# A change to a kernel

A Trainium2 kernel in raw Bass. Each change is traced through the code before it is run; then its result is given, and at the end why.

## The inputs

From the reference program:

~~~python
kernel_name = 'mk_decoder_preln_d1_seqx_r4_79a0c9'
~~~

The reference program's inputs, by name, type and shape:

~~~text
x: float32 [4, 512, 512]
itok_BxS_13_99985: int32 [4, 512]
ctx_2048: float32 [4, 512, 512]
L0_attn_w_gate: float32 [2816, 512]
L0_attn_g_gate: float32 [512]
L0_attn_w_down: float32 [512, 1408]
L0_attn_g_down: float32 [1408]
L0_ffn_gate_w: float32 [8, 512]
L0_ffn_w_gate: float32 [8, 512, 352]
L0_ffn_w_up: float32 [8, 512, 352]
L0_ffn_w_down: float32 [8, 352, 512]
L0_ffn_sw_gate: float32 [512, 704]
L0_ffn_sw_up: float32 [512, 704]
L0_ffn_sw_down: float32 [704, 512]
~~~

## The kernel

This version passes the check below. Parts that the changes do not touch are left out, as marked.

~~~python
from collections import namedtuple
from contextlib import ExitStack
import numpy as np
import concourse.bass as bass
import concourse.mybir as mybir
F32, F16, BF16 = mybir.dt.float32, mybir.dt.float16, mybir.dt.bfloat16
I32 = mybir.dt.int32
ALU = mybir.AluOpType
ACT = mybir.ActivationFunctionType
AX = mybir.AxisListType
P = 128
D = 512
KD = D // P
N = 2048
T = N // P
IA = 1408
KI = IA // P
CW = 352
HALVES = 2
CA = IA // CW
E_B, E_C = 4, 8
J_B = T + E_B - 1
# ... lines 23 to 25 left out
IC = 352
ICP = 384
IS = 704
SHARES = IS // IC
SLOT = KD * 2 * IC + (ICP // P) * D
LOADS_PER_SLOT = 4
CHUNK = SLOT // LOADS_PER_SLOT
SLOTS = SHARES + E_C
CHUNKS = SLOTS * LOADS_PER_SLOT
assert SHARES == 2 and CHUNK * LOADS_PER_SLOT == SLOT
# ... lines 36 to 46 stand in the diff
    todo = [(g, stage, *(span[0] if span else (0, count))) for g, stage, *span in stages]
    begin = min(g + lo for g, _, lo, _ in todo) if begin is None else begin
    end = max(g + hi for g, _, _, hi in todo) if end is None else end
    k_lo, k_hi = kind or (0, count)
    first = max(begin, max(g + max(lo, k_lo) + 2 for g, _, lo, _ in todo))
    turns = max(0, (min(end, min(g + min(hi, k_hi) for g, _, _, hi in todo)) - first) // 2)
    def straight(rounds):
        for r in rounds:
            for g, stage, lo, hi in todo:
                if lo <= r - g < hi:
                    stage(Step(r - g, (r - g) % 2, (r - g) // 2, r - g))
    if turns == 0:
        straight(range(begin, end))
        return
    straight(range(begin, first))
    with engine.Fori(0, turns) as i:
        for c in range(2):
            for g, stage, _, _ in todo:
                t = first + c - g
                stage(Step(i * 2 + t, t % 2, i + t // 2, t))
    straight(range(first + 2 * turns, end))
def routed(s):
    return R0 <= s.first < R1
def shared_part(s):
    k = s.first - (0 if s.first < R0 else J_C)
    return s.h + (k // SHARES - s.first // 2), k % SHARES
def results_before(s):
    if routed(s):
        return s.t - (R0 - R0 // SHARES)
    return shared_part(s)[0] + (0 if s.first < R0 else J_C)
def rows_slot(s):
    return s.u if routed(s) else (s.first - shared_part(s)[1]) % 2
# ... lines 79 to 84 stand in the diff
    engine.wait_ge(sem, (t - (back - 1)) * per)
def build(nc, x, tok, wgate, wdown, ggate, gdown, ctxt, gatew, wmoe, out):
    ctx = ExitStack()
    with ctx:
        def sb(name, shape, dt):
            return ctx.enter_context(nc.sbuf_tensor(name, shape, dt))
        def sem(name):
            return ctx.enter_context(nc.semaphore(name))
        def two(name):
            return [sem(f"{name}{i}") for i in range(2)]
        def dram(name, shape, dt):
            return nc.dram_tensor(name, shape, dt, kind="Internal").ap()
        x1_d, x2_d = (dram(n, (N, D), F32) for n in ("x1_d", "x2_d"))
        hB_d, hC_d = (dram(n, (N, 2 * D), F16) for n in ("hB_d", "hC_d"))
        yB_d = dram("yB_d", (J_B * P, D), F32)
        yC_d = dram("yC_d", (J_C * P, D), F32)
        x3_d = dram("x3_d", (N, D), F32)
        w_hi = sb("w_hi", [P, SLOTS * SLOT], F16)
        w_lo = sb("w_lo", [P, SLOTS * SLOT], F16)
        class Carver:
            def __init__(self, tensor, slot, slots):
                self.flat, self.at, self.end = tensor, slot * SLOT, (slot + slots) * SLOT
            def take(self, n, dt):
                words = n * (2 if dt == F32 else 1)
                view = self.flat[:, self.at:self.at + words]
                self.at += words
                assert self.at <= self.end
                return view if dt == F16 else view.bitcast(dt)
        stage_hi, stage_lo = Carver(w_hi, 0, 4), Carver(w_lo, 0, 4)
        OG = 2 * IA
        wg32 = [stage_hi.take(OG, F32) for _ in range(3)] + [stage_lo.take(OG, F32)]
        wd32 = stage_lo.take(KI * D, F32)
        tern_hi, tern_lo = Carver(w_hi, 4, 2), Carver(w_lo, 4, 2)
        wgT = [tern_hi.take(OG, BF16) for _ in range(3)] + [tern_lo.take(OG, BF16)]
        wdT = tern_lo.take(KI * D, BF16)
        a6h, a6l, a9h, a9l = Carver(w_hi, 6, 1), Carver(w_lo, 6, 1), Carver(w_hi, 9, 1), Carver(w_lo, 9, 1)
# ... lines 121 to 127 left out
        ah, al = Carver(w_hi, 0, 4), Carver(w_lo, 0, 4)
# ... lines 129 to 137 left out
        c_hi, c_lo = Carver(w_hi, 7, 2).take(E_B * KD * D, F16), Carver(w_lo, 7, 2).take(E_B * KD * D, F16)
        b9h = Carver(w_hi, 9, 1)
        bs = [b9h.take(D, F32) for _ in range(2)]
        bpT = [b9h.take(2 * D, F16).rearrange("p (a n) -> p a n", a=2) for _ in range(2)]
        s9h, s9l = Carver(w_hi, 9, 1), Carver(w_lo, 9, 1)
# ... lines 143 to 146 left out
        rowsS = [s9l.take(2 * D, F16) for _ in range(2)]
        fh, fl = Carver(w_hi, SHARES, 2), Carver(w_lo, SHARES, 2)
        xF = [fh.take(D, F32) for _ in range(4)]
        yF = [[fl.take(D, F32) for _ in range(4)] for _ in range(2)]
        wstage = [sb(f"wstage{i}", [P, CHUNK], F32) for i in range(2)]
# ... lines 152 to 199 left out
        selR = [sb(f"selR{i}", [P, P], F16) for i in range(SELS)]
        selJ = [sb(f"selJ{i}", [P, J_C], F16) for i in range(SELS)]
        jF = sb("jF", [P, J_C], F32)
        invB, invC = sb("invB", [P, J_B], I32), sb("invC", [P, J_C], I32)
        expB, expC = sb("expB", [P, J_B], I32), sb("expC", [P, J_C], I32)
# ... lines 205 to 211 left out
        def bank(b, n=512, at=0):
            return banks[:, b, at:at + n]
# ... lines 214 to 241 left out
        w_in, whi_done, wlo_done = two("w_in"), sem("whi_done"), sem("wlo_done")
# ... lines 243 to 247 left out
        s_h, s_hi, s_lo, s_x2out, s_hout = sem("s_h"), sem("s_hi"), sem("s_lo"), two("s_x2out"), two("s_hout")
        s_T, s_ev, s_lg, s_lgev = sem("s_T"), sem("s_ev"), sem("s_lg"), sem("s_lgev")
        pad_done = sem("pad_done")
        exp_done = sem("exp_done")
        c_idx, c_shared, c_rows, c_T, c_ev = sem("c_idx"), two("c_shared"), two("c_rows"), sem("c_T"), sem("c_ev")
# ... lines 253 to 257 left out
        CTX = 2 * D
# ... lines 259 to 262 left out
        def tiles(ap, t):
            return ap[bass.ds(t * P, P), :]
        def alone(engine, name, s, value):
            engine.wait_ge(s, value)
            engine.sem_inc(passed[name], 1)
        def slot_9_free(engine):
            engine.wait_ge(s_lg, T)
            engine.wait_ge(s_hi, T)
            engine.wait_ge(s_lo, T)
            for u in range(2):
# ... lines 273 to 280 stand in the diff
            sp.dma_start(tokI[:], tok[:]).then_inc(tok_in, 16)
            sp.dma_start(gg, ggate.broadcast_to([P, D])).then_inc(gains_in, 16)
            sp.dma_start(gw32[:], gatew[:]).then_inc(gains_in, 16)
            for k in range(KD):
                sp.dma_start(wg32[k], wgate[:, k * OG:(k + 1) * OG]).then_inc(wg_in[k], 16)
                if k < 2:
                    sp.dma_start(xin[k], tiles(x, k)).then_inc(x_in[k], 16)
            sp.dma_start(wd32, wdown[:]).then_inc(wd_in, 16)
            def load_x(s):
                if isinstance(s.t, int) and s.t < 2:
# ... lines 291 to 294 left out
            def load_res(s):
                if isinstance(s.t, int) and s.t == 0:
# ... lines 297 to 299 left out
            def load_ctx(s):
                before(sp, ctx_lo, s.t, 2)
                sp.dma_start(wstage[s.u][:, 0:CTX], ctxt[:, bass.ds(s.t * CTX, CTX)]).then_inc(ctx_in[s.u], 16)
# ... lines 303 to 310 left out
            pipeline(sp, T, stages, end=-2)
            sp.wait_ge(tern_done, KD)
            sp.dma_start(gd, gdown.broadcast_to([P, IA])).then_inc(gd_in, 16)
            pipeline(sp, T, stages, begin=-2)
            def load_w(q, u, wait):
                if wait:
                    sp.wait_ge(wlo_done, q - 1)
                sp.dma_start(wstage[u][:], wmoe[bass.ds(q * P, P), :]).then_inc(w_in[u], 16)
            def b_load(s):
                if isinstance(s.t, int) and s.t < 2:
                    sp.wait_ge(ctx_lo, CTX_CHUNKS)
                load_w(s.t, s.u, not (isinstance(s.t, int) and s.t < 2))
# ... lines 323 to 329 stand in the diff
                sp.dma_start(xS[s.u], tiles(x1_d, s.t)).then_inc(s_x[s.u], 16)
            def s_storex2(s):
                sp.wait_ge(s_x2, s.t + 1)
                sp.dma_start(tiles(x2_d, s.t), xS[s.u]).then_inc(s_x2out[s.u], 16)
            def s_storeh(s):
                sp.wait_ge(s_hi, s.t + 1)
                sp.wait_ge(s_lo, s.t + 1)
                sp.dma_start(tiles(hC_d, s.t), rowsS[s.u]).then_inc(s_hout[s.u], 16)
            def s_stored(s):
# ... lines 339 to 345 stand in the diff
                    return
                if isinstance(s.t, int) and tile == 1:
                    sp.wait_ge(b_T, J_B)
                sp.wait_ge(c_T, results_before(s))
                sp.dma_start(rows[s.u][:], tiles(hC_d, tile)).then_inc(c_shared[s.u], 16)
            def c_sum_in(s):
                tile, half = shared_part(s)
                if half > 0:
                    return
                if isinstance(s.t, int) and s.t == 0:
                    sp.wait_ge(b_out[0], 16 * ((J_B + 1) // 2))
                if isinstance(s.t, int) and s.first == R1 + (R1 - J_C) % SHARES:
                    sp.wait_ge(c_out[0], 16 * ((J_C + 1) // 2))
                if not (isinstance(s.t, int) and s.t == 0):
                    alone(sp, "sp", sh_out, tile * 16)
                sp.dma_start(yrow[0][:], tiles(x2_d, tile)).then_inc(sh_x, 16)
            def c_store(s):
                if routed(s):
                    sp.wait_ge(c_yev, results_before(s) + 1)
                    sp.dma_start(tiles(yC_d, s.t - R0), yrow[s.u][:]).then_inc(c_out[s.u], 16)
                    return
                tile, half = shared_part(s)
                if half == SHARES - 1:
                    sp.wait_ge(c_yev, results_before(s) + 1)
                    sp.dma_start(tiles(x3_d, tile), yrow[0][:]).then_inc(sh_out, 16)
            sp.wait_ge(x1_out[0], 16 * HALF)
# ... lines 372 to 383 stand in the diff
                if isinstance(pair, int) and pair == 0:
                    sp.wait_ge(c_dn, R1)
                alone(sp, "sp", sh_out, (pair + 1) * 32)
                for i in range(2):
                    slot, t = odd * 2 + i, pair * 2 + i
                    if not (isinstance(pair, int) and pair < 2):
                        alone(sp, "sp", f_out[slot], turn * 16)
                    sp.dma_start(xF[slot], tiles(x3_d, t)).then_inc(f_x[slot], 16)
            def f_store(s):
                pair, odd, _ = output_pair(s)
                for i in range(2):
                    alone(sp, "sp", f_o, pair * 2 + (i + 1))
                    sp.dma_start(tiles(out, pair * 2 + i), xF[odd * 2 + i]).then_inc(f_out[odd * 2 + i], 16)
            pipeline(sp, TILES, [(-2, c_rows_in, shared_last), (1, f_load, (TILES - PAIRS, TILES - 1)), (1, c_store),
                                 (0, c_sum_in, shared_last), (1, f_load, (TILES - 1, TILES)), (2, f_store, last)], begin=R1 - 2)
# ... lines 399 to 401 left out
        def _(pool):
# ... lines 403 to 431 left out
            def gains(s, half):
                at = slice(half * IA // HALVES, (half + 1) * IA // HALVES)
# ... lines 434 to 436 left out
                if isinstance(s.t, int) and s.t == 0:
                    pool.wait_ge(gd_in, 16)
                pool.tensor_tensor(swg[s.u][:, at], sw[s.u][:, at], gd[:, at], ALU.mult).then_inc(swg_done, 1)
# ... lines 440 to 459 left out
            pipeline(pool, T, [(-2, small_x), (1, small_g), (3, small_b), (0, lambda s: gains(s, 0)),
                               (0, lambda s: gains(s, 1)), (3, h_lo)])
            def gather(s, order, done, index, inv, dst, table, t0=0):
                pool.tensor_copy(index[s.u][:], inv[:, bass.ds(s.t - t0, 1)]).then_inc(order, 1)
                alone(pool, "pool", order, s.t + (1 - t0))
                pool.indirect_dma_start(out=dst[s.u][:] if dst is rows else dst[s.u], out_offset=None, in_=table[:, :],
                                        in_offset=bass.IndirectOffsetOnAxis(ap=index[s.u][:], axis=0)).then_inc(done[s.u], 16)
# ... lines 467 to 469 left out
            def b_gather(s):
                if not (isinstance(s.t, int) and s.t < 2):
# ... lines 472 to 474 left out
            pipeline(pool, J_B, [(-1, b_gather)])
            for u in range(2):
                pool.wait_ge(b_out[u], 16 * ((J_B + 1 - u) // 2))
                pool.wait_ge(b_rows[u], 16 * ((J_B + 1 - u) // 2))
            def s_gather(s):
                if not (isinstance(s.t, int) and s.t < 2):
                    alone(pool, "pool", s_x2, s.t - 1)
                    alone(pool, "pool", s_y[s.u], s.h * 16)
                gather(s, s_idx, s_y, idx, posB, yS, yB_d)
# ... lines 484 to 490 stand in the diff
            pool.wait_ge(routeC, 1)
            def c_gather(s):
                alone(pool, "pool", c_T, results_before(s) - (0 if isinstance(s.t, int) and s.t == R0 else 1))
                if not (isinstance(s.t, int) and s.t < R0 + 2):
                    alone(pool, "pool", c_rows[s.u], (s.h - R0 // 2) * 16)
                gather(s, c_idx, c_rows, idx, invC, rows, hC_d, R0)
            pipeline(pool, TILES, [(-1, c_gather, (R0, R1))], kind=(R0, R1))
            for u in range(2):
                pool.wait_ge(c_out[u], 16 * ((J_C + 1 - u) // 2))
            def f_gather(s):
                pair, odd, turn = output_pair(s)
                for i in range(2):
                    slot, n = odd * 2 + i, pair * 2 + i
                    if not (isinstance(pair, int) and pair < 2):
                        alone(pool, "pool", f_o, n - 3)
                        alone(pool, "pool", f_y[slot], turn * 32)
                    for c in range(2):
                        pool.tensor_copy(idf[c][slot][:], posC[c][:, bass.ds(n, 1)]).then_inc(f_idx, 1)
                    alone(pool, "pool", f_idx, n * 2 + 2)
                    for c in range(2):
                        pool.indirect_dma_start(out=yF[c][slot], out_offset=None, in_=yC_d[:, :],
                                                in_offset=bass.IndirectOffsetOnAxis(ap=idf[c][slot][:], axis=0)).then_inc(f_y[slot], 16)
            pipeline(pool, TILES, [(1, f_gather, last)])
        @block.scalar
        def _(act):
# ... lines 516 to 521 left out
            act.activation(gw_hi[:], gw32[:], ACT.Copy, scale=SCALE_C).then_inc(gw_done, 1)
            def x_round(s):
# ... lines 524 to 526 left out
                act.activation(xmag[s.u], xcen[s.u], ACT.Copy, bias=MAGIC, scale=cx[s.u][:]).then_inc(x_mag, 1)
# ... lines 528 to 531 left out
            def silu(s, c):
# ... lines 533 to 535 left out
                if not (isinstance(s.t, int) and s.t == 0 and c < 2):
                    act.wait_ge(sw_done, s.t * CA + (c - 1))
                act.activation(sil[c % 2], bank(c % 2, CW), ACT.Silu, scale=dqx[s.u][:]).then_inc(sil_done, 1)
            def dequant_x(s):
                act.wait_ge(smA_s, (s.t + 1) * 3)
                before(act, sw_done, s.t, 2, CA)
                if isinstance(s.t, int) and s.t == 0:
                    act.wait_ge(silu_table, 1)
                act.activation(dqx[s.u][:], smA[s.u][:, 2:3], ACT.Copy, scale=wm127[:, 0:1]).then_inc(x_dq, 1)
            def dequant_g(s):
                act.wait_ge(smG_s, (s.t + 1) * 3)
                before(act, x1_done, s.t, 2)
                act.activation(dqg[s.u][:], smG[s.u][:, 2:3], ACT.Copy, scale=wm127[:, 1:2]).then_inc(g_dq, 1)
# ... lines 549 to 553 left out
            def d_round(s):
                act.wait_ge(g_small, s.t + 1)
                act.wait_ge(g_max, s.t + 1)
                act.activation(swg[s.u], swg[s.u], ACT.Copy, bias=MAGIC, scale=cg[s.u][:]).then_inc(d_mag, 1)
# ... lines 558 to 565 left out
            def ctx_split(s):
                act.wait_ge(ctx_in[s.u], (s.h + 1) * 16)
                at = bass.ds(s.t * CTX, CTX)
                act.activation(c_hi[:, at], wstage[s.u][:, 0:CTX], ACT.Copy, scale=SCALE_B).then_inc(ctx_hi, 1)
            act.wait_ge(means_done, 1)
            for k in range(KD):
                act.activation(wg32[k], wg32[k], ACT.Copy, bias=MAGIC, scale=winv[:, 0:1]).then_inc(round_done, 1)
            stages = [(0, lambda s: silu(s, 0)), (2, d_evac), (0, lambda s: silu(s, 1)), (1, square), (-1, dequant_x),
                      (-2, x_round), (0, lambda s: silu(s, 2)), (-1, x_evac), (1, dequant_g), (0, lambda s: silu(s, 3)),
                      (1, d_round), (3, h_hi), (CTX_LAG, ctx_split, ctx_span)]
            pipeline(act, T, stages, end=0)
            act.wait_ge(wd_in, 16)
            for half in range(2):
                at = slice(half * OG, (half + 1) * OG)
                act.activation(wdT[:, at], wd32[:, at], ACT.Abs, accum_out=asum[:, KD + half:KD + half + 1]).then_inc(abs_done, 1)
            pipeline(act, T, stages, begin=0, end=1)
            act.wait_ge(means_done, 2)
            for half in range(2):
# ... lines 584 to 592 stand in the diff
                act.copy(hT[s.u][:].rearrange("p a n -> p (a n)"), bank(0).bitcast(F16)).then_inc(b_ev, 1)
            def b_silu(s):
                act.wait_ge(b_t, s.t + 1)
                before(act, b_aT, s.t, 2)
                act.activation(bs[s.u], bank(1 + s.u), ACT.Silu, scale=1.0 / SCALE_B).then_inc(b_sil, 1)
            def b_split(s):
                act.wait_ge(b_aT, s.t + 1)
                before(act, b_y, s.t, 2)
                act.copy(bpT[s.u][:, 0, :], bank(3)).then_inc(b_hi, 1)
# ... lines 602 to 608 stand in the diff
                before(act, s_T, s.t, 2)
                if isinstance(s.t, int) and s.t == 2:
                    act.wait_ge(c_T, 1)
                act.copy(rowsS[s.u][:, 0:D], hS).then_inc(s_hi, 1)
            def s_evac(s):
                act.wait_ge(s_T, s.t + 1)
                before(act, s_lg, s.t, 1)
                act.copy(hTS.rearrange("p a n -> p (a n)"), bank(0).bitcast(F16)).then_inc(s_ev, 1)
# ... lines 617 to 625 stand in the diff
                act.wait_ge(c_T, results_before(s) + 1)
                if not (isinstance(s.t, int) and s.t == 0):
                    two_ago = routed(s) and not (isinstance(s.t, int) and s.t == R0)
                    act.wait_ge(c_gu, s.t - 1 if two_ago else s.t)
                act.copy(hT[s.u][:].rearrange("p a n -> p (a n)"), bank(0).bitcast(F16)).then_inc(c_ev, 1)
            def c_silu(s):
                act.wait_ge(c_gu, s.t + 1)
                before(act, c_pT, s.t, 1)
                act.activation(cs[:, 0:IC], bank(1 + s.u, IC), ACT.Silu, scale=1.0 / SCALE_C).then_inc(c_sil, 1)
            def c_split(s):
                act.wait_ge(c_pT, s.t + 1)
# ... lines 637 to 645 stand in the diff
            pipeline(act, TILES, beside_stages, begin=S_ROUNDS + 2, end=R0)
            pipeline(act, TILES, [(0, c_silu), (-1, c_evac), (0, c_split)], begin=R0, kind=(R0, R1))
        @block.vector
        def _(dve):
            r = [0]
            def step(ins):
                r[0] += 1
                ins.then_inc(route, 1)
                dve.wait_ge(route, r[0])
            def routing(experts, tiles_, chosen, inv, experts_of, pos, done, rank_sums, inv_sums, n_mm, n_inv, n_sel, beside):
                E = experts
                step(dve.memset(ohsum[:, 0, 0:E], 0.0))
                for t in range(T):
                    step(dve.tensor_tensor(ohsum[:, t + 1, 0:E], ohsum[:, t, 0:E], oh[:, t, 0:E], ALU.add))
# ... lines 660 to 676 left out
                for c, one in enumerate(chosen):
# ... lines 678 to 690 left out
                    for t in range(T):
                        n = c * T + t
                        if n >= SELS:
                            dve.wait_ge(inv_mm, n_inv + n - SELS + 1)
                        dve.tensor_scalar(selR[n % SELS][:], iotaF[:], rF[:, 3, t:t + 1], None, ALU.is_equal).then_inc(sel_done, 1)
                        dve.tensor_scalar(selJ[n % SELS][:, 0:tiles_], iotaF[:, 0:tiles_], rF[:, 2, t:t + 1], tokid[:, t:t + 1],
                                          ALU.is_equal, ALU.mult).then_inc(sel_done, 1)
                        if t % SELS == SELS - 1:
# ... lines 699 to 715 left out
            routing(E_B, J_B, oh12[:1], invB, expB, [posB], routeB, bank(6, (T + 1) * E_B), bank(7, J_B), 0, 0, 0, lambda: None)
# ... lines 717 to 723 left out
            def x_center(s):
                before(dve, x_mag, s.t, 2)
                dve.wait_ge(x_mom, s.t + 1)
                if isinstance(s.t, int) and s.t == 0:
# ... lines 728 to 789 left out
            def ctx_rest(s):
                dve.wait_ge(ctx_hi, s.t + 1)
                at = bass.ds(s.t * CTX, CTX)
                dve.scalar_tensor_tensor(out=c_lo[:, at], in0=wstage[s.u][:, 0:CTX], scalar=SCALE_B, in1=c_hi[:, at],
# ... lines 794 to 798 left out
            pipeline(dve, T, stages, end=-2)
            dve.wait_ge(gw_done, 1)
            dve.scalar_tensor_tensor(out=gw_lo[:], in0=gw32[:], scalar=SCALE_C, in1=gw_hi[:],
# ... lines 802 to 809 left out
                dve.wait_ge(round_done, n + 1)
                dve.tensor_scalar(dst, rounded, MAGIC, 1.0, ALU.subtract, ALU.min).then_inc(clip_done, 1)
                dve.wait_ge(clip_done, n + 1)
                dve.tensor_scalar(dst, dst, -1.0, None, ALU.max).then_inc(tern_done, 1)
            mean(0, KD, 128, OG * D)
            for k in range(KD):
                ternary(wgT[k], wg32[k], k)
            pipeline(dve, T, stages, begin=-2, end=1)
            mean(1, 2, 0, IA * D)
            for half in range(2):
# ... lines 820 to 829 stand in the diff
                dve.tensor_tensor(bs[s.u], bank(1 + s.u), bs[s.u], ALU.mult).then_inc(b_a, 1)
            def b_rest(s):
                dve.wait_ge(b_hi, s.t + 1)
                dve.tensor_tensor(bpT[s.u][:, 1, :], bank(3), bpT[s.u][:, 0, :], ALU.subtract).then_inc(b_lo, 1)
            def b_rows_out(s):
# ... lines 835 to 841 stand in the diff
                dve.scalar_tensor_tensor(out=xS[s.u], in0=yS[s.u], scalar=1.0 / SCALE_B ** 2, in1=xS[s.u],
                                         op0=ALU.mult, op1=ALU.add).then_inc(s_x2, 1)
                dve.wait_ge(s_x2, s.t + 1)
                before(dve, s_rs, s.t, 1)
                dve.bn_stats(stats1[:], xS[s.u]).then_inc(s_st, 1)
                alone(dve, "dve", s_st, s.t + 1)
                before(dve, s_h, s.t, 1)
                dve.sem_inc(passed["dve"], 1)
                dve.bn_aggr(mv1[:], stats1[:]).then_inc(s_mo, 1)
            def norm2(s):
                dve.wait_ge(s_rs, s.t + 1)
                before(dve, s_hi, s.t, 1)
                before(dve, s_lo, s.t, 1)
                dve.tensor_scalar(hS, xS[s.u], mv1[:, 0:1], rstd1[:], ALU.subtract, ALU.mult).then_inc(s_h, 1)
            def s_rest(s):
                dve.wait_ge(s_hi, s.t + 1)
                dve.tensor_tensor(rowsS[s.u][:, D:2 * D], hS, rowsS[s.u][:, 0:D], ALU.subtract).then_inc(s_lo, 1)
            def keep_logits(s):
                dve.wait_ge(s_lg, s.t + 1)
                dve.tensor_scalar(logits[:, bass.ds(s.t, 1), :].rearrange("p a e -> p (a e)"), bank(7, E_C),
                                  1.0 / SCALE_C, None, ALU.mult).then_inc(s_lgev, 1)
# ... lines 863 to 869 stand in the diff
            def c_rest(s):
                dve.wait_ge(c_hi_s, s.t + 1)
                dve.tensor_tensor(cpT[:, 1, :], bank(5, ICP), cpT[:, 0, :], ALU.subtract).then_inc(c_lo_s, 1)
            def c_rows_out(s):
                if not routed(s):
                    tile, half = shared_part(s)
                    if half == SHARES - 1:
                        dve.wait_ge(c_dn, s.t + 1)
                        dve.wait_ge(sh_x, (tile + 1) * 16)
                        dve.scalar_tensor_tensor(out=yrow[0][:], in0=bank(6), scalar=1.0 / SCALE_C ** 2, in1=yrow[0][:],
                                                 op0=ALU.mult, op1=ALU.add).then_inc(c_yev, 1)
                    return
                dve.wait_ge(c_dn, s.t + 1)
                if isinstance(s.t, int) and s.t == R0:
                    dve.wait_ge(sh_out, R0 // SHARES * 16)
                    dve.wait_ge(b_out[1], 16 * (J_B // 2))
                if not (isinstance(s.t, int) and s.t < R0 + 2):
                    dve.wait_ge(c_out[s.u], (s.h - R0 // 2) * 16)
# ... lines 888 to 896 stand in the diff
                pipeline(dve, TILES, beside_stages, begin=r, end=r + 1)
            dve.wait_ge(s_lgev, T)
            step(dve.tensor_copy(rt2[:], logits[:]))
            iota_e = iotaF[:, 0:E_C].rearrange("p (a e) -> p a e", a=1).broadcast_to([P, T, E_C])
            def over_e(ap):
                return ap.rearrange("p (t a) -> p t a", a=1).broadcast_to([P, T, E_C])
            for c in range(2):
                step(dve.tensor_reduce(m12[:, c, :], rt2[:], AX.X, ALU.max))
                step(dve.tensor_tensor(oh12[c][:], rt2[:], over_e(m12[:, c, :]), ALU.not_equal))
# ... lines 906 to 914 left out
            dve.sem_inc(exp_done, 1)
            step(dve.tensor_tensor(oh[:], oh12[0][:], oh12[1][:], ALU.add))
            beside()
            routing(E_C, J_C, oh12, invC, expC, posC, routeC, bank(7, (T + 1) * E_C), bank(7, J_C, 256), 2, T, 2 * T, beside)
            dve.wait_ge(exp_done, 2)
            step(dve.tensor_reduce(wsum[:], rt[:], AX.X, ALU.add))
            step(dve.reciprocal(wsum[:], wsum[:]))
            step(dve.tensor_scalar(wsum[:], wsum[:], 1.0 / SCALE_C ** 2, None, ALU.mult))
            for c in range(2):
                step(dve.tensor_tensor(rt2[:], oh12[c][:], rt[:], ALU.mult))
                step(dve.tensor_reduce(posF[:], rt2[:], AX.X, ALU.add))
                step(dve.tensor_tensor(wtop[c][:], posF[:], wsum[:], ALU.mult))
            pipeline(dve, TILES, beside_stages, begin=next(rounds_beside), end=R0)
            pipeline(dve, TILES, [(0, c_prod), (0, c_rest), (1, c_rows_out)], begin=R0, end=R1 + 2, kind=(R0, R1))
            def f_sum(s, i):
                pair, odd, turn = output_pair(s)
                slot, n = odd * 2 + i, pair * 2 + i
                terms = ((yF[0][slot], wtop[0][:, bass.ds(n, 1)], f_a), (yF[1][slot], wtop[1][:, bass.ds(n, 1)], f_o))
                dve.wait_ge(f_x[slot], (turn + 1) * 16)
                dve.wait_ge(f_y[slot], (turn + 1) * 32)
                for k, (term, factor, done) in enumerate(terms):
                    if k > 0:
                        dve.wait_ge(f_a, n + 1)
                    dve.scalar_tensor_tensor(out=xF[slot], in0=term, scalar=factor, in1=xF[slot],
                                             op0=ALU.mult, op1=ALU.add).then_inc(done, 1)
            pipeline(dve, TILES, [(0, c_prod), (2, lambda s: f_sum(s, 0), last), (0, c_rest), (1, c_rows_out),
                                  (2, lambda s: f_sum(s, 1), last)], begin=R1 + 2)
        @block.tensor
        def _(pe):
# ... lines 944 to 948 left out
            def route_inverse(to, tiles_, numbers, count, n_sel):
                for n in numbers:
                    pe.wait_ge(sel_done, n_sel + 2 * n + 2)
                    pe.matmul(to, selR[n % SELS][:], selJ[n % SELS][:, 0:tiles_],
# ... lines 953 to 956 left out
            route_inverse(bank(7, J_B), J_B, range(T), T, 0)
# ... lines 958 to 966 left out
            def gate_up(s, c):
                if c == 0:
                    if isinstance(s.t, int) and s.t == 0:
                        pe.wait_ge(tern_done, KD)
                    pe.wait_ge(x_ev, s.t + 1)
                if not (isinstance(s.t, int) and s.t == 0 and c < 2):
                    pe.wait_ge(sw_done, s.t * CA + (c - 1))
                for half in range(2):
                    at = half * IA + c * CW
                    for k in range(KD):
                        mm = pe.matmul(bank(2 * half + c % 2, CW), xqT[s.u][:, k * P:(k + 1) * P], wgT[k][:, at:at + CW],
# ... lines 978 to 985 left out
            def down(s):
                if isinstance(s.t, int) and s.t == 0:
# ... lines 988 to 996 left out
            pipeline(pe, T, stages, end=1)
            pe.wait_ge(abs_done, KD + 2)
            pe.matmul(bank(7, 2), onesF[:], asum[:, KD:KD + 2], start=True, stop=True).then_inc(tot_done, 1)
            pipeline(pe, T, stages, begin=1)
            def turn_rows(source, done):
                for k in range(2 * KD):
                    mm = pe.transpose(bank(0).bitcast(F16)[:, k * P:(k + 1) * P], source[:, k * P:(k + 1) * P], eyeH[:])
                mm.then_inc(done, 1)
# ... lines 1005 to 1010 left out
            def b_turn(s):
                pe.wait_ge(b_rows[s.u], (s.h + 1) * 16)
                before(pe, b_ev, s.t, 1)
                turn_rows(rows[s.u], b_T)
            expert = {}
            def b_first(s):
# ... lines 1017 to 1019 left out
                e = pe.value_load(expB[0:1, bass.ds(s.t, 1)], min_val=0, max_val=E_B - 1)
                split_product(bank(1 + s.u), lambda k, p: hT[s.u][:, p * KD + k, :],
                              lambda k, p: (c_hi, c_lo)[p][:, bass.ds(e * (KD * D) + k * D, D)], KD).then_inc(b_t, 1)
# ... lines 1023 to 1025 left out
                for k in range(KD):
                    mm = pe.transpose(bank(3, P, k * P), bs[s.u][:, k * P:(k + 1) * P], eyeF[:])
                mm.then_inc(b_aT, 1)
            def b_second(s):
                pe.wait_ge(b_lo, s.t + 1)
                before(pe, b_yev, s.t, 2)
                pe.sem_inc(passed["pe"], 1)
                e = pe.value_load(expB[0:1, bass.ds(s.t, 1)], min_val=0, max_val=E_B - 1)
                split_product(bank(4 + s.u), lambda k, p: bpT[s.u][:, p, k * P:(k + 1) * P],
                              lambda k, p: (c_hi, c_lo)[p][:, bass.ds(e * (KD * D) + k * D, D)], KD).then_inc(b_y, 1)
# ... lines 1036 to 1047 stand in the diff
                split_product(bank(7, E_C), lambda k, p: hTS[:, p * KD + k, :],
                              lambda k, p: (gw_hi, gw_lo)[p][:, k * E_C:(k + 1) * E_C], KD).then_inc(s_lg, 1)
# ... lines 1050 to 1056 stand in the diff
                    pe.wait_ge(c_rows[s.u], (s.h - (R0 // 2 - 1)) * 16)
                elif s.first >= R1:
                    pe.wait_ge(c_shared[s.u], (shared_part(s)[0] - (R0 // SHARES - 1)) * 16)
                elif not (isinstance(s.t, int) and s.t == 0):
                    pe.wait_ge(c_shared[s.u], shared_part(s)[0] * 16)
                turn_rows(rowsS[0] if isinstance(s.t, int) and s.t == 0 else rows[s.u], c_T)
            def slot_of(s):
                if not routed(s):
                    return shared_part(s)[1] * SLOT
                e = pe.value_load(expC[0:1, bass.ds(s.t - R0, 1)], min_val=0, max_val=E_C - 1)
                return e * SLOT + SHARES * SLOT
            def weights(slot, p, at, n):
                return (w_hi, w_lo)[p][:, bass.ds(slot + at, n)]
            def c_gate_up(s):
                pe.wait_ge(c_ev, results_before(s) + 1)
# ... lines 1072 to 1078 left out
            def c_turn_p(s):
# ... lines 1080 to 1084 left out
            def c_down(s):
                half = 0 if routed(s) else shared_part(s)[1]
                pe.wait_ge(c_lo_s, s.t + 1)
                if half == 0 and not (isinstance(s.t, int) and s.t == 0):
                    pe.wait_ge(c_yev, results_before(s))
                pe.sem_inc(passed["pe"], 1)
                slot = slot_of(s)
                split_product(bank(6), lambda k, p: cpT[:, p, k * P:(k + 1) * P],
                              lambda k, p: weights(slot, p, KD * 2 * IC + k * D, D), ICP // P,
                              half == 0, routed(s) or half == SHARES - 1).then_inc(c_dn, 1)
            c_stages = [(0, c_gate_up), (-1, c_turn), (1, c_down), (0, c_turn_p)]
            pe.wait_ge(gw_done, 2)
# ... lines 1097 to 1104 stand in the diff
            pipeline(pe, TILES, c_stages, begin=S_ROUNDS + 3, end=S_ROUNDS + 4)
            groups = S_ROUNDS + 4
            for r in range(groups, groups + 2 * T // SELS):
                pipeline(pe, TILES, c_stages, begin=r, end=r + 1)
                route_inverse(bank(7, J_C, 256), J_C, range((r - groups) * SELS, (r - groups + 1) * SELS), 2 * T, 2 * T)
            pipeline(pe, TILES, c_stages, begin=groups + 2 * T // SELS, end=R0)
            pe.wait_ge(routeC, 1)
            pe.wait_ge(wlo_done, CHUNKS)
            pipeline(pe, TILES, c_stages, begin=R0, kind=(R0, R1))
def layouts(x, tok, w_gate, g_gate, w_down, g_down, ctx, gate_w, we_gate, we_up, we_down, sw_gate, sw_up, sw_down):
    def steps(w):
        return w.reshape(-1, P, w.shape[1]).transpose(1, 0, 2)
    def padded(w, rows):
        return np.concatenate([w, np.zeros((rows - w.shape[0], w.shape[1]), w.dtype)])
    def slot(gate, up, down):
        both = np.concatenate([steps(gate), steps(up)], axis=2).reshape(P, -1)
        return np.concatenate([both, steps(padded(down, ICP)).reshape(P, -1)], axis=1)
    parts = [slice(h * IC, (h + 1) * IC) for h in range(SHARES)]
    slots = [slot(sw_gate[:, a], sw_up[:, a], sw_down[a]) for a in parts]
    slots += [slot(we_gate[e], we_up[e], we_down[e]) for e in range(E_C)]
    moe = np.concatenate(slots, axis=1)
    return {
# ... lines 1127 to 1134 left out
        "wmoe": moe.reshape(P, CHUNKS, CHUNK).transpose(1, 0, 2).reshape(CHUNKS * P, CHUNK),
# ... lines 1136 to 1138 left out
def kernel(**inputs):
# ... lines 1140 to 1144 left out
    args = {n[3:]: nc.dram_tensor(n, a.shape, mybir.dt.from_np(a.dtype), kind="ExternalInput").ap() for n, a in arrays.items()}
    out = nc.dram_tensor("out_x", (N, D), F32, kind="ExternalOutput").ap()
# ... lines 1147 to 1149 left out
~~~

## The check

Each version is built for the chip and then run in the instruction-level simulator with its race detector on. The run must end, and the outputs must be finite and agree with the reference within bounds. A version can fail by a data race, a semaphore race, a deadlock, NaN or inf, wrong values, a read of memory that it has not written, or a refusal by the build. The simulator fills memory that was never written with NaN and refuses most reads of bytes that still belong to an earlier tile.

## Change 1, to the kernel above

~~~diff
--- before.py
+++ after.py
@@ -36,11 +36,11 @@
 EPS_LN, EPS_RMS, EPS_Q = 1e-5, 1e-6, 1e-5
 MAGIC = 12582912.0
 SCALE_B, SCALE_C = 256.0, 64.0
-R0 = 24
+R0 = 20
 R1 = R0 + J_C
 TILES = SHARES * T + J_C
-S_ROUNDS = T - 1
 PAIRS = T // 2
+S_ROUNDS = PAIRS
 SELS = 8
 Step = namedtuple("Step", "t u h first")
 def pipeline(engine, count, stages, begin=None, end=None, kind=None):
@@ -79,6 +79,8 @@
 def output_pair(s):
     k = s.first - (TILES - PAIRS)
     return s.t - (TILES - PAIRS), k % 2, s.h + (k // 2 - s.first // 2)
+def of_pair(stage, i):
+    return lambda s: stage(Step(s.t * 2 + i, i, s.t, s.first * 2 + i))
 def before(engine, sem, t, back, per=1):
     if isinstance(t, int) and t < back:
         return
@@ -273,8 +275,12 @@
                 engine.wait_ge(s_hout[u], 16 * HALF)
                 engine.wait_ge(s_x2out[u], 16 * HALF)
         last = (TILES - PAIRS, TILES)
-        W_REST = CHUNKS - J_B
-        W_FREE = (SLOTS - 1) * LOADS_PER_SLOT - J_B
+        W_B = (SLOTS - 3) * LOADS_PER_SLOT
+        W_REST = CHUNKS - W_B
+        W_FREE = W_REST - LOADS_PER_SLOT
+        W_LAG = S_ROUNDS - 2
+        pairs = (0, PAIRS)
+        assert W_B <= 2 * J_B and W_LAG + W_REST <= R0
         block = ctx.enter_context(nc.Block())
         @block.sync
         def _(sp):
@@ -323,7 +329,8 @@
             def b_store(s):
                 sp.wait_ge(b_yev, s.t + 1)
                 sp.dma_start(tiles(yB_d, s.t), yrow[s.u][:]).then_inc(b_out[s.u], 16)
-            pipeline(sp, J_B, [(-1, b_load), (1, b_store)])
+            w_pairs = (0, W_B // 2)
+            pipeline(sp, J_B, [(1, b_store), (-1, of_pair(b_load, 0), w_pairs), (-1, of_pair(b_load, 1), w_pairs)])
             def s_load(s):
                 before(sp, s_x2out[s.u], s.h, 1, 16)
                 before(sp, s_h, s.t, 2)
@@ -339,7 +346,7 @@
                 alone(sp, "sp", s_hout[s.u], (s.h + 1) * 16)
                 alone(sp, "sp", s_x2out[s.u], (s.h + 1) * 16)
             def s_loadw(s):
-                load_w(s.t + J_B, (s.u + J_B) % 2, True)
+                load_w(s.t + W_B, s.u, True)
             def c_rows_in(s):
                 tile, half = shared_part(s)
                 if half > 0 or isinstance(s.t, int) and s.t == 0:
@@ -372,12 +379,16 @@
             sp.wait_ge(x1_out[1], 16 * HALF)
             sp.wait_ge(b_y, J_B)
             shared_first, shared_last = (0, R0), (R1, TILES)
-            pipeline(sp, TILES, [(-2, s_loadw, (0, W_REST)), (-2, s_stored, (0, T)), (-2, c_rows_in, shared_first),
-                                 (-3, s_storex2, (0, T)), (-3, s_storeh, (0, T)), (-5, s_load, (0, T)), (1, c_store),
-                                 (0, c_sum_in, shared_first)],
+            w_rest = (0, W_REST)
+            pipeline(sp, TILES, [(W_LAG - 1, s_loadw, w_rest), (-1, of_pair(s_stored, 0), pairs), (-1, of_pair(s_stored, 1), pairs),
+                                 (-2, c_rows_in, shared_first),
+                                 (-2, of_pair(s_storex2, 0), pairs), (-2, of_pair(s_storeh, 0), pairs),
+                                 (-3, of_pair(s_load, 0), pairs),
+                                 (-2, of_pair(s_storex2, 1), pairs), (-2, of_pair(s_storeh, 1), pairs),
+                                 (-3, of_pair(s_load, 1), pairs), (1, c_store), (0, c_sum_in, shared_first)],
                      end=S_ROUNDS)
-            pipeline(sp, TILES, [(-2, c_rows_in, shared_first), (-2, s_loadw, (0, W_REST)), (1, c_store), (0, c_sum_in, shared_first)],
-                     begin=S_ROUNDS, end=R0)
+            pipeline(sp, TILES, [(W_LAG - 1, s_loadw, w_rest), (-2, c_rows_in, shared_first), (1, c_store),
+                                 (0, c_sum_in, shared_first)], begin=S_ROUNDS, end=R0)
             pipeline(sp, TILES, [(1, c_store)], begin=R0, end=R1 - 2, kind=(R0, R1))
             def f_load(s):
                 pair, odd, turn = output_pair(s)
@@ -484,7 +495,8 @@
             def s_rstd(s):
                 alone(pool, "pool", s_mo, s.t + 1)
                 rsqrt_chain(s_small, s.t, mv1[:, 1:2], EPS_LN, var1[:], rstd1[:], s_rs)
-            pipeline(pool, T, [(-4, s_gather), (-3, s_rstd)])
+            pipeline(pool, PAIRS, [(-2, of_pair(s_rstd, 0)), (-3, of_pair(s_gather, 0)), (-2, of_pair(s_rstd, 1)),
+                                   (-3, of_pair(s_gather, 1))])
             for u in range(2):
                 pool.wait_ge(s_hout[u], 16 * HALF)
                 pool.wait_ge(s_y[u], 16 * HALF)
@@ -584,9 +596,10 @@
                 at = slice(half * OG, (half + 1) * OG)
                 act.activation(wd32[:, at], wd32[:, at], ACT.Copy, bias=MAGIC, scale=winv[:, 1:2]).then_inc(round_done, 1)
             pipeline(act, T, stages, begin=1)
-            def split_hi(s, q, u, h):
-                act.wait_ge(w_in[u], (h + 1) * 16)
-                act.activation(w_hi[:, bass.ds(q * CHUNK, CHUNK)], wstage[u][:], ACT.Copy, scale=SCALE_C).then_inc(whi_done, 1)
+            def split_hi(s, first=0):
+                act.wait_ge(w_in[s.u], (s.h + (first // 2 + 1)) * 16)
+                act.activation(w_hi[:, bass.ds((s.t + first) * CHUNK, CHUNK)], wstage[s.u][:], ACT.Copy,
+                               scale=SCALE_C).then_inc(whi_done, 1)
             def b_evac(s):
                 act.wait_ge(b_T, s.t + 1)
                 before(act, b_t, s.t, 2)
@@ -602,7 +615,9 @@
             act.wait_ge(z_done, T)
             act.wait_ge(x1_out[0], 16 * HALF)
             act.wait_ge(x1_out[1], 16 * HALF)
-            pipeline(act, J_B, [(-1, b_evac), (0, b_silu), (0, b_split), (0, lambda s: split_hi(s, s.t, s.u, s.h))])
+            w_pairs = (0, W_B // 2)
+            pipeline(act, J_B, [(-1, b_evac), (0, of_pair(split_hi, 0), w_pairs), (0, b_silu), (0, b_split),
+                                (0, of_pair(split_hi, 1), w_pairs)])
             def s_split(s):
                 act.wait_ge(s_h, s.t + 1)
                 before(act, s_hout[s.u], s.h, 1, 16)
@@ -617,9 +632,7 @@
             def s_w(s):
                 if isinstance(s.t, int) and s.t == W_FREE:
                     slot_9_free(act)
-                q, odd = s.t + J_B, J_B % 2
-                c = s.u + odd
-                split_hi(s, q, c % 2, s.h + (J_B // 2 + c // 2))
+                split_hi(s, W_B)
             def c_evac(s):
                 if rows_slot(s) != s.u:
                     return
@@ -637,9 +650,11 @@
                 before(act, c_dn, s.t, 1)
                 act.copy(cpT[:, 0, :], bank(5, ICP)).then_inc(c_hi_s, 1)
             act.wait_ge(b_y, J_B)
-            pipeline(act, TILES, [(0, c_silu), (-1, c_evac), (-3, s_split, (0, T)), (-2, s_evac, (0, T)), (0, c_split),
-                                  (-1, s_w, (0, W_REST))], end=S_ROUNDS)
-            beside_stages = [(0, c_silu), (-1, c_evac), (0, c_split), (-1, s_w, (0, W_REST))]
+            w_rest = (0, W_REST)
+            pipeline(act, TILES, [(0, c_silu), (-1, of_pair(s_evac, 0), pairs), (-2, of_pair(s_split, 0), pairs), (-1, c_evac),
+                                  (0, c_split), (-1, of_pair(s_evac, 1), pairs), (-2, of_pair(s_split, 1), pairs),
+                                  (W_LAG, s_w, w_rest)], end=S_ROUNDS)
+            beside_stages = [(0, c_silu), (-1, c_evac), (0, c_split), (W_LAG, s_w, w_rest)]
             pipeline(act, TILES, beside_stages, begin=S_ROUNDS, end=S_ROUNDS + 2)
             act.wait_ge(exp_done, 1)
             act.activation(rt[:], rt[:], ACT.Exp).then_inc(exp_done, 1)
@@ -820,10 +835,10 @@
                 at = slice(half * OG, (half + 1) * OG)
                 ternary(wdT[:, at], wd32[:, at], KD + half)
             pipeline(dve, T, stages, begin=1)
-            def split_lo(q, u):
-                at = bass.ds(q * CHUNK, CHUNK)
-                dve.wait_ge(whi_done, q + 1)
-                dve.scalar_tensor_tensor(out=w_lo[:, at], in0=wstage[u][:], scalar=SCALE_C, in1=w_hi[:, at],
+            def split_lo(s, first=0):
+                at = bass.ds((s.t + first) * CHUNK, CHUNK)
+                dve.wait_ge(whi_done, s.t + (first + 1))
+                dve.scalar_tensor_tensor(out=w_lo[:, at], in0=wstage[s.u][:], scalar=SCALE_C, in1=w_hi[:, at],
                                          op0=ALU.mult, op1=ALU.subtract).then_inc(wlo_done, 1)
             def b_prod(s):
                 dve.wait_ge(b_sil, s.t + 1)
@@ -835,7 +850,9 @@
                 dve.wait_ge(b_y, s.t + 1)
                 before(dve, b_out[s.u], s.h, 1, 16)
                 dve.tensor_copy(yrow[s.u][:], bank(4 + s.u)).then_inc(b_yev, 1)
-            pipeline(dve, J_B, [(0, b_prod), (0, b_rest), (1, b_rows_out), (0, lambda s: split_lo(s.t, s.u))])
+            w_pairs = (0, W_B // 2)
+            pipeline(dve, J_B, [(0, of_pair(split_lo, 0), w_pairs), (0, b_prod), (0, b_rest), (1, b_rows_out),
+                                (0, of_pair(split_lo, 1), w_pairs)])
             def residual2(s):
                 dve.wait_ge(s_x[s.u], (s.h + 1) * 16)
                 dve.wait_ge(s_y[s.u], (s.h + 1) * 16)
@@ -863,7 +880,7 @@
             def s_w(s):
                 if isinstance(s.t, int) and s.t == W_FREE:
                     slot_9_free(dve)
-                split_lo(s.t + J_B, (s.u + J_B) % 2)
+                split_lo(s, W_B)
             def c_prod(s):
                 dve.wait_ge(c_sil, s.t + 1)
                 dve.tensor_tensor(cs[:, 0:IC], bank(3 + s.u, IC), cs[:, 0:IC], ALU.mult).then_inc(c_p, 1)
@@ -888,9 +905,13 @@
                 dve.tensor_copy(yrow[s.u][:], bank(6)).then_inc(c_yev, 1)
             dve.wait_ge(b_y, J_B)
             dve.memset(cs[:, IC:ICP], 0.0).then_inc(pad_done, 1)
-            beside_stages = [(0, c_prod), (0, c_rest), (1, c_rows_out), (-1, s_w, (0, W_REST))]
-            pipeline(dve, TILES, [(-3, residual2, (0, T)), (0, c_prod), (-1, keep_logits, (0, T)), (-3, norm2, (0, T)),
-                                  (-3, s_rest, (0, T)), (0, c_rest), (1, c_rows_out), (-1, s_w, (0, W_REST))], end=S_ROUNDS)
+            w_rest = (0, W_REST)
+            beside_stages = [(0, c_prod), (0, c_rest), (1, c_rows_out), (W_LAG, s_w, w_rest)]
+            pipeline(dve, TILES, [(-2, of_pair(residual2, 0), pairs), (0, c_prod), (0, of_pair(keep_logits, 1), pairs),
+                                  (-2, of_pair(norm2, 0), pairs), (-2, of_pair(residual2, 1), pairs),
+                                  (-2, of_pair(s_rest, 0), pairs), (-1, of_pair(keep_logits, 0), pairs), (0, c_rest),
+                                  (-2, of_pair(norm2, 1), pairs), (1, c_rows_out), (-2, of_pair(s_rest, 1), pairs),
+                                  (W_LAG, s_w, w_rest)], end=S_ROUNDS)
             rounds_beside = iter(range(S_ROUNDS, TILES))
             def beside():
                 r = next(rounds_beside)
@@ -1036,12 +1057,13 @@
             pe.wait_ge(ctx_lo, CTX_CHUNKS)
             pe.wait_ge(x1_done, T)
             pipeline(pe, J_B, [(0, b_first), (-1, b_turn), (1, b_second), (0, b_turn_a)])
-            def s_turn(s):
-                pe.wait_ge(s_hi, s.t + 1)
-                pe.wait_ge(s_lo, s.t + 1)
-                if not (isinstance(s.t, int) and s.t == 0):
-                    pe.wait_ge(c_ev, s.h + s.u)
-                turn_rows(rowsS[s.u], s_T)
+            def s_turn(s, i):
+                pe.wait_ge(s_hi, s.t * 2 + (i + 1))
+                pe.wait_ge(s_lo, s.t * 2 + (i + 1))
+                turned = s.h + (s.u if i == 0 else 1)
+                if not (isinstance(turned, int) and turned == 0):
+                    pe.wait_ge(c_ev, turned)
+                turn_rows(rowsS[i], s_T)
             def s_router(s):
                 pe.wait_ge(s_ev, s.t + 1)
                 before(pe, s_lgev, s.t, 1)
@@ -1050,7 +1072,7 @@
             def c_turn(s):
                 if rows_slot(s) != s.u:
                     return
-                pe.wait_ge(s_ev, s.t + 1 if s.first < S_ROUNDS else T)
+                pe.wait_ge(s_ev, s.t * 2 + 1 if s.first < PAIRS else T)
                 if not (isinstance(s.t, int) and s.t == 0):
                     pe.wait_ge(c_ev, results_before(s))
                 if routed(s):
@@ -1097,8 +1119,9 @@
             pe.wait_ge(wlo_done, SHARES * LOADS_PER_SLOT)
             pe.wait_ge(b_yev, J_B)
             pe.wait_ge(pad_done, 1)
-            pipeline(pe, TILES, [(0, c_gate_up), (-1, c_turn), (-1, s_router, (0, T)), (1, c_down), (-2, s_turn, (0, T)),
-                                 (0, c_turn_p)], end=S_ROUNDS)
+            pipeline(pe, TILES, [(0, c_gate_up), (0, of_pair(s_router, 1), pairs), (-1, lambda s: s_turn(s, 0), pairs), (1, c_down),
+                                 (-1, of_pair(s_router, 0), pairs), (-1, c_turn), (0, c_turn_p),
+                                 (-1, lambda s: s_turn(s, 1), pairs)], end=S_ROUNDS)
             pipeline(pe, TILES, c_stages, begin=S_ROUNDS, end=S_ROUNDS + 3)
             pe.wait_ge(s_lgev, T)
             route_sums(E_C, 2, 7)
~~~

### Trace

1. Hunks in order.
 - R0 24→20; S_ROUNDS 15→PAIRS.
 - `of_pair` makes a tile step from a pair step.
 - W_B, W_REST, W_FREE, W_LAG are set, and W_B and W_LAG + W_REST are asserted.
 - SP: B loads two chunks per round (`wstage`, `w_in`); `s_loadw` is offset by W_B; the S stages are paired.
 - Pool: `s_rstd` and `s_gather` are paired.
 - ACT: `split_hi` has a new signature; B and S lists are paired (w_hi, whi_done).
 - DVE: the same for `split_lo`, `residual2`, `norm2`, `s_rest`, `keep_logits` (w_lo, wlo_done, hS, bank 7).
 - PE: `s_turn(s, i)`, the `c_turn` wait on `s_ev`, and stage order (bank 0, bank 7).

2. Constants. T=16, J_B=19, SLOTS=10, CHUNKS=40. W_B=28, W_REST=12, W_FREE=8, W_LAG=6, S_ROUNDS=8. The assertions read 28<=38 and 18<=20. J_C's line is left out; it cancels where R0 matters. `rows_slot` is 0 before R0; R0 stays even, so R1=R0+J_C keeps its parity. `results_before`, `R0 // 2` and `R0 // SHARES` scale to 10.

3. `of_pair`: pair p gives tile 2p+i, u=i, h=p. In a Fori, h becomes the runtime pair number, which is the right buffer turn. `first` doubles likewise, and loops start two trips past each stage's start, so `before` needs no integer special case there.

4. Chunks in B: does a buffer get overwritten? Load q waits `wlo_done >= q-1`, meaning q-2 is finished. For q=2,3 the waits are 1 and 2; for q=27, 26. `split_hi` waits (h+1)*16 for pair h. In S, chunk 28+t waits (h+15)*16, after 14 loads per buffer. Counts agree, and the next load follows the ACT wait, so increments never mix.

5. Where do the 28 chunks land? Slots 0..6. c_hi and c_lo sit in slots 7 and 8 and are still read in B; chunks 28..35 reach them after ACT and DVE `wait_ge(b_y, J_B)`. Slots 5 and 6 are new in B. Chunk 24 is written in round 12, after ACT has waited on `b_T` and hence on gathers of rows that phase A finished. Some phase A lines for slot 6 are left out; nothing printed uses it in B.

6. B order: SP round r needs chunks 2r and 2r+1 split. The second follows `b_split(r)` on ACT and `b_rows_out(r-1)` on DVE. The latter waits for `b_out` of r-3, stored in SP round r-2. No cycle.

7. Slot 9: ACT reaches W_FREE at round 14, in `pipeline(..., begin=S_ROUNDS + 2, end=R0)`. There first=10 and turns=(18-10)//2=4, so `s.t` is a runtime value and `slot_9_free(act)` is never issued. Is chunk 36 then written over live S data? SP loads chunk 36 in round 13, after `s_stored` has waited for every s_hout and s_x2out (last at round 6), and ACT waits for that load. Those stores follow the last s_hi, s_lo and s_x2. hTS is last read by the router in PE round 7, and `c_silu(14)` waits `c_gu` of round 14, later on PE. The write is ordered through those chains. DVE takes round 14 as a single `beside` round or, if later, behind `whi_done`, which follows the same chain.

8. Bank 0. PE round r is gate_up(r), router(1,r), turn(0,r+1), down(r-1), router(0,r+1), c_turn(r+1 if even), turn_p(r), turn(1,r+1).
 - r=-1: turn(0,0) has turned=0 and no wait. Router waits `s_ev>=1`. c_turn(0) waits 1. turn(1,0) waits `c_ev>=1`.
 - r=0: router(1,0) waits s_ev 2; turn(0,1) has turned=0+1=1; turn(1,1) has 1 and follows router(0,1) at s_ev 3.
 - r=1: router(1,1) waits 4; turn(0,2) has 1; c_turn(2) waits s_ev 5 and c_ev 1; turn(1,2) waits c_ev 2.
 - r=7: c_turn(8) has first=8, so it waits s_ev 16, produced by turn(1,7) in round 6.
 Every writer of bank 0 sees the previous evacuation. The loop covers rounds 3..6, where first stays below 8.

9. rowsS[0] is read by c_turn(0) after s_T. `s_split` of tile 2 has the `c_T>=1` wait, and `s.t == 2` is still an integer because ACT runs straight: first=8 and turns=0. DVE writes its lower half after s_hi.

10. ACT against DVE, round r. evac(0,r+1) needs s_T 2r+3 and s_lg 2r+2, both early on PE. split(0,r+2) needs norm2(0,r+2), which DVE issues before keep(0,r+1). evac(1,r+1) needs turn(1), whose s_hi and s_lo of 2r+4 come from the previous round. c_split needs c_turn_p, which comes earlier. DVE keep(1,r) then keep(0,r+1) count 2r+2 and 2r+3, in tile order. No wait points at a later item of a waiting engine.

11. Pool: residual2 of tile 2r+4 wants s_rs 2r+4 from rstd1 of pair r+1, Pool round r-1. norm2(1) wants rstd1 of pair r+2; before it stands gather0(r+3), which needs s_x2>=2r+5, already given by residual2(0,r+2). mv1 and rstd1 are guarded by the s_h wait before `bn_aggr`.

12. SP: load of tile 2r+4 in round r-1 needs x2out of the same buffer, stored just before it, and s_h 2r+3. stored(p) runs in round p-1, ahead of the stores of pair p+1, so the s_hout and s_x2out increments stay separated. c_rows_in in round 0 reads hC_d tile 1, with pair 1 confirmed that round and pair 0 earlier. c_sum_in reads x2_d tile r/2, confirmed too. The Trainium skill's DMA page asks for waiting on the full completion count before dependent DMAs, which these stages do.

13. After S: PE's route groups end at round 16, below R0=20, and the last s_w is in round 17. PE waits `wlo_done >= 40` before the routed `c_gate_up` and `c_down`. R0-relative counts for c_rows, c_shared and sh_out give 16 at first use. The `beside` calls keep the same relative offsets.

14. Forecast: no fault is found. The riskiest access is ACT's write of chunk 36 to slot 9 without its explicit wait; SP's `s_stored` waits before the load, together with `c_gu`, close it. The residual risk is slot 6 in phase B, where some lines are left out.

Verdict before the run: it passes the check (chance of passing: 85 in 100).

### Result

The version deadlocked.

~~~text
DeadlockException: Deadlock detected!
simulate(): machine quiescent with 24 timeline(s) still parked — deadlock:
  core 0 I-1746: parked on SemWait { wait: SyncWait { sync_type: semaphore, id: 222, ant_name: Some("c_T"), wait_mode: sem_ge_reg, wait_value: None, wait_reg: Some("Pool_tmp_1743") }, receive_overhead_ns: 8 }
  core 0 I-3033: parked on SemWait { wait: SyncWait { sync_type: semaphore, id: 222, ant_name: Some("c_T"), wait_mode: sem_ge_imm, wait_value: Some(11), wait_reg: None }, receive_overhead_ns: 4 }
  core 0 I-5203: parked on SemWait { wait: SyncWait { sync_type: semaphore, id: 228, ant_name: Some("c_phi"), wait_mode: sem_ge_imm, wait_value: Some(20), wait_reg: None }, receive_overhead_ns: 7 }
  core 0 I-644: parked on SemWait { wait: SyncWait { sync_type: semaphore, id: 231, ant_name: Some("c_yev"), wait_mode: sem_ge_imm, wait_value: Some(10), wait_reg: None }, receive_overhead_ns: 0 }
  core 0 I-8216: parked on SemWait { wait: SyncWait { sync_type: semaphore, id: 218, ant_name: Some("c_shared0"), wait_mode: sem_ge_reg, wait_value: None, wait_reg: Some("PE_tmp_8213") }, receive_overhead_ns: 29 }
[cut]
~~~

## Trying a fix

In the printed part, `c_shared0` is awaited through a PE register, so `c_turn` runs in a loop. `pipeline(pe, TILES, c_stages, begin=groups + 2 * T // SELS, end=R0)` now covers 16 to 19 and, without `kind`, makes two trips. The second trip's last `c_turn` is step 20, routed, but its `first` is 18, so it waits `c_shared[0]` for 10*16=160. Tiles 1 to 9 give 144. `c_T` stays at 10: `c_evac` of 20 waits 11, `c_rest` of 19 waits 20 on `c_phi` (likely `c_hi_s`), and `c_store` of 19 waits 10 on `c_yev`. Change 1's R0 and S_ROUNDS lines turned one straight round, 23, into four. The repair must trace step 20 as an integer; `kind=(0, R0)` on that call does so. ACT's `s_w` span already leaves 18 and 19 straight.

~~~diff
--- before.py
+++ after.py
@@ -1131,5 +1131,5 @@
                 pipeline(pe, TILES, c_stages, begin=r, end=r + 1)
                 route_inverse(bank(7, J_C, 256), J_C, range((r - groups) * SELS, (r - groups + 1) * SELS), 2 * T, 2 * T)
-            pipeline(pe, TILES, c_stages, begin=groups + 2 * T // SELS, end=R0)
+            pipeline(pe, TILES, c_stages, begin=groups + 2 * T // SELS, end=R0, kind=(0, R0))
             pe.wait_ge(routeC, 1)
             pe.wait_ge(wlo_done, CHUNKS)
~~~

With `kind`, the turns are (19-16)//2=1: rounds 16 and 17 loop, 18 and 19 run straight. Step 20 then takes the routed branch and waits 16 on `c_rows[0]`, which Pool's gather supplies once `c_T` is 10. No wait or buffer is added. The routed part and the six shared tiles after R1 have not yet run with the new R0; their printed counts agree, but a race or a count in a left-out line could still show. Chance of passing: 88 in 100.

The patched version passed the check.

The run confirms that bounding this one PE call lets the program end with correct values and no race found; the patched version was not run on a chip. The patch cures the fault: it adds no wait, and gives up only the looping of rounds 18 and 19, now straight. The run also covers the six shared tiles after R1, which the forecast left open. The printed code shows no other place that must be mended.

## Why change 1 failed

`pipeline` gives every `Fori` step a fixed `first`, and `routed(s)` reads only that. A loop must therefore not carry a stage that depends on `routed(s)` across R0; a span, `kind` or the bounds of the call can keep it from doing so.

The rule comes from the code. Before the change the call began at 19+4=23 and ended at 24: one round is too short for a loop, so `c_turn` met R0 as an integer step. A chip would hang too (not run), as the Trainium skill's page on debugging hangs names unsatisfiable waits.

The trace in hindsight. Step 13 is where the fault was missed. Its remark "PE's route groups end at round 16, below R0=20" is true, but it stopped at that number and never expanded the next call, the one the patched version bounds. It assumed that the remaining rounds behaved as before. Its claim that the R0-relative count for sh_out gives 16 at first use is also wrong, though harmless: `dve.wait_ge(sh_out, R0 // SHARES * 16)` waits for 160, which the stores of the ten shared tiles that precede step R0 supply.

The `turns` formula that exposes the loop had already been applied to ACT in step 7 and used for the S loop in step 8.

Step 2's remarks that `rows_slot` is 0 before R0 and that `R0 // 2` scales to 10 are true, but they looked only at parity and counts, not at which `first` a looped t=20 receives. Step 10's "No wait points at a later item" covered the S rounds only.

Step 7's recount of ACT holds: `s_w` ends that loop at round 18, so its `c_evac` of t=20 is straight. Step 3 says that loops start two trips past each stage's start; by `pipeline` it is at least two rounds, which is one trip, and its conclusion about `before` still holds. Step 14's "no fault is found" and the verdict fell with the call that step 13 skipped.

To carry over. When a change moves phase bounds around a helper that unrolls some rounds and loops the rest, recompute start, trip count and last tile for every call and every stage offset. Check that each compile-time field such as `first` still classes the last looped tile correctly.
